# A change to a kernel

A Trainium2 kernel in raw Bass for eight cores. Each change is traced through the code before it is run; then its result is given, and at the end why.

## The inputs

From the reference program:

~~~python
kernel_name = 'mk_recurrent_d1_jaxref_4096_0382c7'
def setup_inputs(seed: int = 0):
    np.random.seed(seed)
    _w = jnp.asarray
    def _L0_attn_setup():
        import math
        import jax, jax.numpy as jnp
        import numpy as np
        NUM_HEADS = 32
        NUM_KV_HEADS = 8
        HEAD_DIM = 128
        ROPE_THETA = 10000.0
        def rotate_half(x):
            x1, x2 = jnp.split(x, 2, axis=-1)
            return jnp.concatenate((-x2, x1), axis=-1)
        def rope_cos_sin(seq_len, dim, dtype):
            pos = jnp.arange(seq_len, dtype=jnp.float32)[:, None]
            freqs = jnp.exp(-jnp.arange(0, dim, 2, dtype=jnp.float32) * (math.log(ROPE_THETA) / dim))
            ang = pos * freqs
            cos = jnp.concatenate([jnp.cos(ang), jnp.cos(ang)], axis=-1)
            sin = jnp.concatenate([jnp.sin(ang), jnp.sin(ang)], axis=-1)
            return (cos[:, None, :].astype(dtype), sin[:, None, :].astype(dtype))
        key = jax.random.key(seed)
        k1, k2, k3, k4, k5 = jax.random.split(key, 5)
        B, S, Hd = (1, 2048, 4096)
        kv_dim = NUM_KV_HEADS * HEAD_DIM
        s = 0.02
        return {'hidden_states': jax.random.normal(k1, (B, S, Hd), jnp.float32), 'Wq': jax.random.normal(k2, (Hd, Hd), jnp.float32) * s, 'Wk': jax.random.normal(k3, (kv_dim, Hd), jnp.float32) * s, 'Wv': jax.random.normal(k4, (kv_dim, Hd), jnp.float32) * s, 'Wo': jax.random.normal(k5, (Hd, Hd), jnp.float32) * s}
    _L0_attn_in = _L0_attn_setup()
    def _L0_ffn_setup():
        import jax, jax.numpy as jnp
        import numpy as np
        LORA_R = 16
        SCALE = 16.0 / np.sqrt(16.0)
        NUM_EXPERTS = 4
        TOP_K = 2
        IN_F = 4096
        OUT_F = 4096
        key = jax.random.key(seed)
        k_x, k_a, k_b, k_r = jax.random.split(key, 4)
        x = jax.random.normal(k_x, (2, 2048, IN_F), dtype=jnp.float32)
        A = jax.random.normal(k_a, (NUM_EXPERTS, LORA_R, IN_F), dtype=jnp.float32) * (1.0 / np.sqrt(IN_F))
        B = jax.random.normal(k_b, (NUM_EXPERTS, OUT_F, LORA_R), dtype=jnp.float32) * 0.02
        Wr = jax.random.normal(k_r, (NUM_EXPERTS, IN_F), dtype=jnp.float32) * 0.02
        return {'x': x, 'A': A, 'B': B, 'Wr': Wr}
    _L0_ffn_in = _L0_ffn_setup()
    _d = {
        "L0_attn_hidden_states": _L0_attn_in["hidden_states"],
        "L0_attn_Wq": _L0_attn_in["Wq"],
        "L0_attn_Wk": _L0_attn_in["Wk"],
        "L0_attn_Wv": _L0_attn_in["Wv"],
        "L0_attn_Wo": _L0_attn_in["Wo"],
        "L0_ffn_A": _L0_ffn_in["A"],
        "L0_ffn_B": _L0_ffn_in["B"],
        "L0_ffn_Wr": _L0_ffn_in["Wr"],
    }
    _x0 = _d["L0_attn_hidden_states"]
    _d["L0_attn_hidden_states"] = jax.random.normal(jax.random.fold_in(jax.random.key(seed), 1), (8, 2048, 4096), dtype=_x0.dtype)
    del _x0
    return _d
~~~

## The kernel

This version passes the check below. Parts that the changes do not touch are left out, as marked.

~~~python
import math
from contextlib import ExitStack
import numpy as np
import concourse.bass as bass
import concourse.mybir as mybir
from concourse.bass_utils import run_bass_kernel_spmd
F32 = mybir.dt.float32
BF16 = mybir.dt.bfloat16
AF = mybir.ActivationFunctionType
ALU = mybir.AluOpType
AX = mybir.AxisListType
S = 2048
H = 4096
NHB = H // 128
NQH = 32
NKV = 8
TC = 512
NC = S // TC
NOB = NQH + 2 * NKV
INV_H = 1.0 / H
ISD = 1.0 / math.sqrt(128.0)
OBS = [("K", 0, 0), ("V", 0, 0)]
for _g in range(NKV):
    OBS += [("Q", _g, 0), ("Q", _g, 1)]
    if _g + 1 < NKV:
        OBS += [("K", _g + 1, 0), ("Q", _g, 2), ("V", _g + 1, 0), ("Q", _g, 3)]
    else:
        OBS += [("Q", _g, 2), ("Q", _g, 3)]
PU = [(o, c) for c in range(NC) for o in (0, 1)] + [(o, c) for o in range(2, NOB) for c in range(NC)]
NPU = len(PU)
LAST_PU = {o: p for p, (o, c) in enumerate(PU)}
PU_OF = {(OBS[o], c): p for p, (o, c) in enumerate(PU)}
NSLOT = 4 * NPU
START = 2 * NC
def ob_block(ob):
    kind, g, n = ob
    return {"Q": 4 * g + n, "K": NQH + g, "V": NQH + NKV + g}[kind]
CHUNKS = []
for _h in range(NQH):
    for _i in range(16):
        if _i < 8:
            CHUNKS.append((_h, _i, 0, _i + 1, True))
        else:
            CHUNKS.append((_h, _i, 0, 8, False))
            CHUNKS.append((_h, _i, 1, _i + 1 - 8, True))
NCHK = len(CHUNKS)
HALVES = [(h, j, b) for h in range(NQH) for j in range(4) for b in range(1 if j < 2 else 2)]
HALF_OF = {x: n for n, x in enumerate(HALVES)}
UNITS = [(h, j) for h in range(NQH) for j in range(4)]
T_LAG = 3
EV_LAG = 4
FIRST_SLOT = 46
LAST_GROUP = 672
def slot_of(s):
    if s < LAST_GROUP:
        return FIRST_SLOT + s
    return FIRST_SLOT + LAST_GROUP + (2 * (s - LAST_GROUP)) // 3
STEPS = {}
for _s in range(NCHK + 8):
    STEPS.setdefault(slot_of(_s), []).append(_s)
LAST_CHUNK = {}
for _s, (_h, _i, _b, _n, _e) in enumerate(CHUNKS):
    LAST_CHUNK[(_h, _i // 4, _b)] = _s
    LAST_CHUNK[(_h, _i // 4)] = _s
PV_AT = {}
for _n, (_h, _j, _b) in enumerate(HALVES):
    PV_AT.setdefault(LAST_CHUNK[(_h, _j)] + EV_LAG + _b, []).append(_n)
OEV_AT = {}
for _u, (_h, _j) in enumerate(UNITS):
    OEV_AT.setdefault(LAST_CHUNK[(_h, _j)] + EV_LAG + (1 if _j < 2 else 2), []).append(_u)
OLOAD_AT = {}
for _c in range(NC):
    _u = min(u for s, us in OEV_AT.items() for u in us if slot_of(s) > 4 * (NPU - NC + _c + 1))
    OLOAD_AT.setdefault(_u, []).append(_c)
def on_scalar(s):
    return s % 2 == 1
MAX_CNT, MIN_CNT, EA_CNT, CMB_CNT = [], [], [], []
TEVD_CNT, TEVA_CNT = [], []
_mx = _mn = _ea = _cm = _td = _ta = 0
for _s, (_h, _i, _b, _n, _e) in enumerate(CHUNKS):
    _mx += 1
    _mn += _b
    _ea += _b
    if _e:
        _cm += 1 + _b
    if on_scalar(_s):
        _ta += 1
    else:
        _td += 1
    MAX_CNT.append(_mx)
    MIN_CNT.append(_mn)
    EA_CNT.append(_ea)
    CMB_CNT.append(_cm)
    TEVD_CNT.append(_td)
    TEVA_CNT.append(_ta)
ROPE_CNT, VT_CNT = [], []
_r = _v = 0
for _o, _c in PU:
    if OBS[_o][0] == "V":
        _v += 1
    else:
        _r += 1
    ROPE_CNT.append(_r)
    VT_CNT.append(_v)
NROPE, NVT = _r, _v
def build_nc():
    nc = bass.Bass("TRN2", target_bir_lowering=False)
    st = ExitStack()
    xC = nc.dram_tensor("xC", [NC, 128, NHB * TC], F32, kind="ExternalInput")
    xT = nc.dram_tensor("xT", [H, S], F32, kind="ExternalInput")
    Wblk = nc.dram_tensor("Wblk", [NOB, 128, 4096], F32, kind="ExternalInput")
    Wo_blk = nc.dram_tensor("Wo_blk", [32, 128, 4096], F32, kind="ExternalInput")
    aw_in = nc.dram_tensor("aw_blk", [128, NHB * 68], F32, kind="ExternalInput")
    bc_in = nc.dram_tensor("bcat", [64, 4096], F32, kind="ExternalInput")
    cn_in = nc.dram_tensor("consts", [128, 512], F32, kind="ExternalInput")
    cf_in = nc.dram_tensor("cf32", [128, 32], F32, kind="ExternalInput")
    tg_in = nc.dram_tensor("trig", [128, 4096], F32, kind="ExternalInput")
    outT = nc.dram_tensor("outT", [H, S], F32, kind="ExternalOutput")
    OTs = nc.dram_tensor("OTs", [NC, 128, NQH * TC], BF16, kind="Internal")
    M2s = nc.dram_tensor("M2s", [64, S], BF16, kind="Internal")
    def sem(name):
        return st.enter_context(nc.semaphore(name))
    def sb(ctx, name, shape, dt):
        return ctx.enter_context(nc.sbuf_tensor(name, shape, dt))
# ... lines 125 to 128 left out
    ident = const_sb[:, 0:128]
# ... lines 130 to 134 left out
    with ExitStack() as p1:
        trig = sb(p1, "trig_sb", [128, 2 * S], BF16)
        qraw = [sb(p1, f"qraw{i}", [128, TC], BF16) for i in range(2)]
        rot = sb(p1, "rot", [128, TC], BF16)
        kt0 = sb(p1, "kt0", [128, S], BF16)
        vt0 = sb(p1, "vt0", [128, 16, 128], BF16)
        negm = sb(p1, "negm", [128, 8], F32)
        shift = sb(p1, "shift", [128, 8], F32)
        den = sb(p1, "den", [128, 8], F32)
        ea = sb(p1, "ea", [128, 8], F32)
        dsum = sb(p1, "dsum", [128, 8], F32)
        rden = sb(p1, "rden", [128, 8], F32)
        with ExitStack() as p1b:
            kt1 = sb(p1b, "kt1", [128, S], BF16)
            vt1 = sb(p1b, "vt1", [128, 16, 128], BF16)
            qring = [sb(p1b, f"qring{i}", [128, TC], BF16) for i in range(8)]
            pr = [sb(p1b, f"pr{i}", [128, 1024], BF16) for i in range(4)]
            ptt = [sb(p1b, f"ptt{i}", [128, 8, TC], BF16) for i in range(2)]
            ost = [sb(p1b, f"ost{i}", [128, TC], BF16) for i in range(2)]
        with ExitStack() as p0:
            sq = [sb(p0, f"sq{i}", [128, 4096], BF16) for i in range(2)]
# ... lines 156 to 173 left out
    kt, vt = [kt0, kt1], [vt0, vt1]
# ... lines 175 to 180 left out
    def psums(*shapes):
        with ExitStack() as ps:
            return [ps.enter_context(nc.psum_tensor(n, s, d)) for n, s, d in shapes]
    pp0, pp1, ps0, ps1, p_pt, p_o = psums(
        ("pp0", [128, TC], F32), ("pp1", [128, TC], F32), ("ps0", [128, 1024], F32), ("ps1", [128, 1024], F32),
        ("p_pt", [128, 1024], BF16), ("p_o", [128, TC], F32))
    p_pr, p_s = [pp0, pp1], [ps0, ps1]
    _a, _b, sx0, sy0, sx1, sy1, p_g, p_aw = psums(
        ("pu0", [128, TC], F32), ("pu1", [128, TC], F32), ("sx0", [128, TC], F32), ("sy0", [128, TC], F32),
        ("sx1", [128, TC], F32), ("sy1", [128, TC], F32), ("p_g", [128, TC], F32), ("p_aw", [128, TC], F32))
# ... lines 191 to 205 left out
    s_proj, s_pev, s_rot, s_rope, s_vt, s_vev = (
        sem(n) for n in ("s_proj", "s_pev", "s_rot", "s_rope", "s_vt", "s_vev"))
    s_qk, s_max, s_min, s_exp, s_ea, s_sum2, s_rec, s_scale, s_t, s_tevd, s_teva, s_pv, s_oev = (
        sem(n) for n in ("s_qk", "s_max", "s_min", "s_exp", "s_ea", "s_sum2", "s_rec", "s_scale", "s_t", "s_tevd",
                         "s_teva", "s_pv", "s_oev"))
# ... lines 211 to 218 left out
    for t in range(4 * START, max(STEPS) + 1):
        if t in vt_at:
            pt_uses.append(("V", vt_at[t]))
        for s in STEPS.get(t, []):
            if 0 <= s - T_LAG < NCHK:
                pt_uses.append(("T", s - T_LAG))
    use_before = {u: (pt_uses[n - 1] if n else None) for n, u in enumerate(pt_uses)}
    def wait_transpose_bank(t, use):
        was = use_before[use]
        if was is None:
            return
        kind, k = was
        if kind == "V":
            t.wait_ge(s_vev, VT_CNT[k])
        elif on_scalar(k):
            t.wait_ge(s_teva, TEVA_CNT[k])
        else:
            t.wait_ge(s_tevd, TEVD_CNT[k])
    def pe_sums(t, c):
        if c >= 2:
            t.wait_ge(s_mv, 3 * (c - 1))
        for q in range(4):
            n = 4 * c + q
            t.wait_ge(s_sq, n + 1)
            for k in range(8):
                hb = 8 * q + k
                t.matmul(p_sx[c % 2][:], ones, xn[c][:, hb * TC:(hb + 1) * TC], start=(hb == 0), stop=(hb == NHB - 1))
                mm = t.matmul(p_sy[c % 2][:], ones, sq[n % 2][:, k * TC:(k + 1) * TC],
                              start=(hb == 0), stop=(hb == NHB - 1))
            mm.then_inc(s_sum, 1)
    def pe_quarter(t, p, k):
        o, c = PU[p]
        if k == 0:
            if c == 0:
                t.wait_ge(d_w[o % 2], 16 * (o // 2 + 1))
            if p < START and o == 0:
                t.wait_ge(s_xn, 8 * (c + 1))
            if p >= 2:
                t.wait_ge(s_pev, p - 1)
        for hb in range(8 * k, 8 * k + 8):
            mm = t.matmul(p_pr[p % 2][:], wg[o % 2][:, hb * 128:(hb + 1) * 128], xn[c][:, hb * TC:(hb + 1) * TC],
                          start=(hb == 0), stop=(hb == NHB - 1))
        if k == 3:
            mm.then_inc(s_proj, 1)
    def pe_transpose_v(t, p):
        t.wait_ge(s_pev, p + 1)
        wait_transpose_bank(t, ("V", p))
        for b in range(4):
            mm = t.transpose(p_pt[:, b * 128:(b + 1) * 128], qraw[p % 2][:, b * 128:(b + 1) * 128], ident)
        mm.then_inc(s_vt, 1)
    def pe_router(t, c):
        if c == 0:
            t.wait_ge(d_aw, 16)
        else:
            t.wait_ge(s_mid2, c)
        for hb in range(NHB):
            mm = t.matmul(p_aw[0:68, :], aw[:, hb * 68:(hb + 1) * 68], xn[c][:, hb * TC:(hb + 1) * TC],
                          start=(hb == 0), stop=(hb == NHB - 1))
        mm.then_inc(s_aw, 1)
    def pe_logits(t, c):
        t.wait_ge(s_lgt, c + 1)
        if c >= 1:
            t.wait_ge(s_vev, c)
        for b in range(4):
            mm = t.transpose(p_g[:, b * 4:(b + 1) * 4], lgt[0:4, b * 128:(b + 1) * 128], eye4)
        mm.then_inc(s_lgp, 1)
    def pe_gates(t, c):
        t.wait_ge(s_gch, 12 * (c + 1))
        for b in range(4):
            mm = t.matmul(p_g[0:64, b * 128:(b + 1) * 128], gx[:, b * 64:(b + 1) * 64], ident4, start=True, stop=True)
        mm.then_inc(s_gp, 1)
    def pe_start(t):
        t.wait_ge(d_const, 16)
        t.wait_ge(d_cf, 16)
        pe_sums(t, 0)
        pe_sums(t, 1)
        for c in range(NC):
            for k in range(4):
                pe_quarter(t, 2 * c, k)
            pe_router(t, c)
            pe_logits(t, c)
            for k in range(4):
                pe_quarter(t, 2 * c + 1, k)
            pe_gates(t, c)
            if c + 2 < NC:
                pe_sums(t, c + 2)
            t.wait_ge(s_g4, c + 1)
            pe_transpose_v(t, 2 * c + 1)
    def pe_scores(t, s):
        h, i, b, nb, end = CHUNKS[s]
        g, qi = h // 4, 4 * h + i // 4
        if s >= 2:
            t.wait_ge(s_exp, s - 1)
        if i % 4 == 0 and b == 0:
            t.wait_ge(s_rope, ROPE_CNT[PU_OF[(("Q", g, h % 4), i // 4)]])
        lhs = qring[qi % 8][:, (i % 4) * 128:(i % 4 + 1) * 128]
        n = nb * 128
        for x in range(0, n, 512):
            w = min(512, n - x)
            diag = end and x + w == n
            mm = t.matmul(p_s[s % 2][:, x:x + w], lhs, kt[g % 2][:, b * 1024 + x:b * 1024 + x + w],
                          start=True, stop=not diag)
            if diag:
                mm = t.matmul(p_s[s % 2][:, n - 128:n], ident, maskneg, start=False, stop=True)
        mm.then_inc(s_qk, 1)
    def pe_transpose(t, s):
        h, i, b, nb, end = CHUNKS[s]
        t.wait_ge(s_scale, s + 1)
        wait_transpose_bank(t, ("T", s))
        for k in range(nb):
            mm = t.transpose(p_pt[:, k * 128:(k + 1) * 128], pr[s % 4][:, k * 128:(k + 1) * 128], ident)
        mm.then_inc(s_t, 1)
    def pe_values(t, n):
        h, j, b = HALVES[n]
        g, u = h // 4, UNITS.index((h, j))
        last = LAST_CHUNK[(h, j, b)]
        before = last - 1 if j < 2 else last - 2
        for s in (before, last):
            if on_scalar(s):
                t.wait_ge(s_teva, TEVA_CNT[s])
            else:
                t.wait_ge(s_tevd, TEVD_CNT[s])
        if b == 0 and u >= 1:
            t.wait_ge(s_oev, u)
        if b == 0 and h % 4 == 0:
            t.wait_ge(s_vev, VT_CNT[PU_OF[(("V", g, 0), j)]])
        nkb = 4 * j + 4
        for kb in range(8 * b, min(nkb, 8 * b + 8)):
            v0 = max(0, kb - 4 * j) * 128
            mm = t.matmul(p_o[:, v0:TC], vt[g % 2][:, kb, :], ptt[n % 2][:, kb - 8 * b, v0:TC],
                          start=(kb == 0), stop=(kb == nkb - 1))
        mm.then_inc(s_pv, 1)
    def pe_output(t):
        t.wait_ge(s_oev, len(UNITS))
        t.wait_ge(s_exp, NCHK)
        t.wait_ge(d_bcat, 16)
        t.wait_ge(d_mids, 16)
        for nb in range(32):
            o = NOB + nb
            t.wait_ge(d_w[o % 2], 16 * (o // 2 + 1))
            for c in range(NC):
                k = 4 * nb + c
                if nb == 0:
                    t.wait_ge(d_o[2 * c], 16)
                    t.wait_ge(d_o[2 * c + 1], 16)
                if k >= 4:
                    t.wait_ge(s_mul, k - 3)
                t.matmul(p_dl[k % 4][:], bcat[0:64, nb * 128:(nb + 1) * 128], mids[0:64, c * TC:(c + 1) * TC],
                         start=True, stop=True).then_inc(s_dl, 1)
                for h in range(NQH):
                    mm = t.matmul(p_st[k % 4][:], wg[o % 2][:, h * 128:(h + 1) * 128], xn[c][:, h * TC:(h + 1) * TC],
                                  start=(h == 0), stop=(h == NQH - 1))
                mm.then_inc(s_st, 1)
    def pe_program(t):
        pe_start(t)
        for sl in range(4 * START, max(STEPS) + 1):
            if sl in vt_at:
                pe_transpose_v(t, vt_at[sl])
            if sl < NSLOT:
                pe_quarter(t, sl // 4, sl % 4)
            for s in STEPS.get(sl, []):
                if s < NCHK:
                    pe_scores(t, s)
                for n in PV_AT.get(s, []):
                    pe_values(t, n)
                if 0 <= s - T_LAG < NCHK:
                    pe_transpose(t, s - T_LAG)
        pe_output(t)
    def act_squares(a, c, quarters):
        for q in quarters:
            n = 4 * c + q
            a.wait_ge(d_x[n], 16)
            if n >= 2:
                a.wait_ge(s_sum, n - 1)
            a.activation(sq[n % 2][:], xn[c][:, 8 * q * TC:8 * (q + 1) * TC], AF.Square).then_inc(s_sq, 1)
    def act_rstd(a, c):
        a.wait_ge(s_mv, 3 * (c + 1))
        a.activation(lnv[:], var[:], AF.Ln, bias=EPS_c).then_inc(s_ln, 1)
        a.wait_ge(s_ln, c + 1)
        if c >= 2:
            a.wait_ge(s_xn, 8 * (c - 1))
        a.activation(rstd[c % 2][:], lnv[:], AF.Exp, scale=-0.5).then_inc(s_rstd, 1)
    def act_evict_projection(a, p):
        o, c = PU[p]
        a.wait_ge(s_proj, p + 1)
        if p >= 2:
            if OBS[PU[p - 2][0]][0] == "V":
                a.wait_ge(s_vt, VT_CNT[p - 2])
            else:
                a.wait_ge(s_rope, ROPE_CNT[p - 2])
        if OBS[o][0] == "Q":
            a.activation(qraw[p % 2][:], p_pr[p % 2][:], AF.Copy, scale=ISD).then_inc(s_pev, 1)
        else:
            a.copy(qraw[p % 2][:], p_pr[p % 2][:]).then_inc(s_pev, 1)
    def act_logits(a, c):
        a.wait_ge(s_aw, c + 1)
        if c >= 1:
            a.wait_ge(s_lgp, c)
        a.copy(lgt[0:4, :], p_aw[64:68, :]).then_inc(s_lgt, 1)
    def act_gate_exp(a, c):
        a.wait_ge(s_gch, 12 * c + 8)
        a.activation(dl[:], dl[:], AF.Exp).then_inc(s_gexp, 1)
    def act_gates(a, c):
        a.wait_ge(s_gp, c + 1)
        if c >= 1:
            a.wait_ge(s_mid2, c)
        a.copy(g4[:], p_g[0:64, :]).then_inc(s_g4, 1)
    def act_start(a):
        a.wait_ge(d_cf, 16)
# ... lines 428 to 430 left out
        act_rstd(a, 1)
        for c in range(NC):
            if c + 2 < NC:
                act_squares(a, c + 2, (0, 1))
            act_evict_projection(a, 2 * c)
# ... lines 436 to 438 left out
            act_gates(a, c)
            if c + 2 < NC:
                act_squares(a, c + 2, (2, 3))
                act_rstd(a, c + 2)
    def act_evict_transposed(a, s):
        h, i, b, nb, end = CHUNKS[s]
        n = HALF_OF[(h, i // 4, b)]
        a.wait_ge(s_t, s + 1)
        if n >= 2:
            a.wait_ge(s_pv, n - 1)
        r = i % 4
        a.copy(ptt[n % 2][:, 0:nb, r * 128:(r + 1) * 128], p_pt[:, 0:nb * 128]).then_inc(s_teva, 1)
    def act_exp(a, s):
        h, i, b, nb, end = CHUNKS[s]
        k = s % 8
        if b == 0:
            a.wait_ge(s_max, MAX_CNT[s])
            bias = negm[:, k:k + 1]
        else:
            a.wait_ge(s_min, MIN_CNT[s])
            bias = shift[:, k:k + 1]
        if s >= 4:
            a.wait_ge(s_t, s - 3)
        a.activation(pr[s % 4][:, 0:nb * 128], p_s[s % 2][:, 0:nb * 128], AF.Exp, bias=bias,
                     accum_out=den[:, k:k + 1]).then_inc(s_exp, 1)
        if b == 1:
            ka = (s - 1) % 8
            a.activation(ea[:, k:k + 1], negm[:, ka:ka + 1], AF.Exp, bias=bias, scale=-1.0).then_inc(s_ea, 1)
    def act_evict_o(a, u):
        h, j = UNITS[u]
        a.wait_ge(s_pv, HALF_OF[(h, j, 0 if j < 2 else 1)] + 1)
        if u >= 2:
            a.wait_ge(d_ost[u % 2], 16 * (u // 2))
        a.copy(ost[u % 2][:], p_o[:]).then_inc(s_oev, 1)
    def act_output(a):
        for k in range(128):
            a.wait_ge(s_dl, k + 1)
            if k >= 2:
                a.wait_ge(s_mul, k - 1)
            a.activation(gt3[k % 2][:], p_dl[k % 4][:], AF.Silu).then_inc(s_gate, 1)
    def act_program(a):
        act_start(a)
        for sl in range(4 * START, max(STEPS) + 1):
            if sl % 4 == 0 and START < sl // 4 <= NPU:
                act_evict_projection(a, sl // 4 - 1)
            for s in STEPS.get(sl, []):
                for u in OEV_AT.get(s, []):
                    act_evict_o(a, u)
                if 0 <= s - EV_LAG < NCHK and on_scalar(s - EV_LAG):
                    act_evict_transposed(a, s - EV_LAG)
                if s < NCHK:
                    act_exp(a, s)
        act_output(a)
    def dve_mean_var(v, c):
        v.wait_ge(s_sum, 4 * (c + 1))
        if c >= 1:
            v.wait_ge(s_ln, c)
        v.tensor_scalar(mean[:], p_sx[c % 2][:], INV_H, None, ALU.mult).then_inc(s_mv, 1)
        v.wait_ge(s_mv, 3 * c + 1)
        v.tensor_tensor(var[:], mean[:], mean[:], ALU.mult).then_inc(s_mv, 1)
        v.wait_ge(s_mv, 3 * c + 2)
        v.scalar_tensor_tensor(var[:], p_sy[c % 2][:], INV_H, var[:], ALU.mult, ALU.subtract).then_inc(s_mv, 1)
    def dve_normalise(v, c):
        v.wait_ge(s_rstd, c + 1)
        v.scalar_tensor_tensor(nmr[c % 2][:], mean[:], -1.0, rstd[c % 2][:], ALU.mult, ALU.mult).then_inc(s_nmr, 1)
        r_bc = bass.AP(rstd[c % 2], 0, [[TC, 128], [0, 4], [1, TC]])
        n_bc = bass.AP(nmr[c % 2], 0, [[TC, 128], [0, 4], [1, TC]])
        for q in range(8):
            x4 = bass.AP(xn[c], 4 * q * TC, [[NHB * TC, 128], [TC, 4], [1, TC]])
            v.tensor_tensor(x4, x4, r_bc, ALU.mult).then_inc(s_xm, 1)
            if q == 0:
                v.wait_ge(s_nmr, c + 1)
            v.wait_ge(s_xm, 8 * c + q + 1)
            v.tensor_tensor(x4, x4, n_bc, ALU.add).then_inc(s_xn, 1)
    def dve_rotate(v, p):
        o, c = PU[p]
        kind, g, n = OBS[o]
        r = ROPE_CNT[p] - 1
        cos = trig[:, c * TC:(c + 1) * TC]
        q = qraw[p % 2]
        v.wait_ge(s_pev, p + 1)
        if r >= 1:
            v.wait_ge(s_rope, r)
        v.tensor_tensor(rot[0:64, :], q[64:128, :], trig[64:128, S + c * TC:S + (c + 1) * TC], ALU.mult).then_inc(s_rot, 1)
        v.tensor_tensor(rot[64:128, :], q[0:64, :], trig[0:64, S + c * TC:S + (c + 1) * TC], ALU.mult).then_inc(s_rot, 1)
        v.wait_ge(s_rot, 3 * r + 2)
        v.tensor_tensor(q[:], q[:], cos, ALU.mult).then_inc(s_rot, 1)
        if kind == "Q":
            h = 4 * g + n
            dst = qring[(4 * h + c) % 8][:]
            if h >= 2:
                v.wait_ge(s_qk, LAST_CHUNK[(h - 2, c)] + 1)
        else:
            dst = kt[g % 2][:, c * TC:(c + 1) * TC]
            if g >= 2 and c == 0:
                v.wait_ge(s_qk, 96 * (g - 1))
        v.wait_ge(s_rot, 3 * r + 3)
        v.tensor_tensor(dst, q[:], rot[:], ALU.add).then_inc(s_rope, 1)
    def dve_evict_v(v, p):
        o, c = PU[p]
        g = OBS[o][1]
        v.wait_ge(s_vt, VT_CNT[p])
        if g >= 2 and c == 0:
            v.wait_ge(s_pv, 24 * (g - 1))
        v.tensor_copy(vt[g % 2][:, 4 * c:4 * c + 4, :], p_pt[:, 0:TC]).then_inc(s_vev, 1)
    def dve_router(v, c):
        n = 12 * c
        l_e = bass.AP(lg, 0, [[16, 128], [4, 4], [1, 4], [0, 4]])
        l_o = bass.AP(lg, 0, [[16, 128], [4, 4], [0, 4], [1, 4]])
        cmp4 = bass.AP(gcmp, 0, [[64, 128], [16, 4], [4, 4], [1, 4]])
        eq4 = bass.AP(geq, 0, [[64, 128], [16, 4], [4, 4], [1, 4]])
        tri4 = bass.AP(cf_sb, 8, [[32, 128], [0, 4], [1, 16]])
        eq3 = bass.AP(geq, 0, [[64, 128], [16, 4], [1, 16]])
        l3 = bass.AP(lg, 0, [[16, 128], [4, 4], [1, 4]])
        d3 = bass.AP(dl, 0, [[16, 128], [4, 4], [1, 4]])
        max_bc = bass.AP(gmax, 0, [[4, 128], [1, 4], [0, 4]])
        d_bc = bass.AP(dl, 0, [[16, 128], [1, 16], [0, 16]])
        rec_bc = bass.AP(grec, 0, [[4, 128], [1, 4], [0, 64]])
        gx3 = bass.AP(gx, 0, [[256, 128], [16, 16], [1, 16]])
        gx2 = bass.AP(gx, 0, [[256, 128], [64, 4], [1, 64]])
        v.wait_ge(s_lgp, c + 1)
        v.tensor_copy(lg[:], p_g[:, 0:16]).then_inc(s_gch, 1)
        v.wait_ge(s_gch, n + 1)
        v.tensor_tensor(cmp4, l_o, l_e, ALU.is_gt).then_inc(s_gch, 1)
        v.tensor_tensor(eq4, l_o, l_e, ALU.is_equal).then_inc(s_gch, 1)
        v.wait_ge(s_gch, n + 3)
        v.tensor_tensor(eq3, eq3, tri4, ALU.mult).then_inc(s_gch, 1)
        v.wait_ge(s_gch, n + 4)
        v.tensor_tensor(gcmp[:], gcmp[:], geq[:], ALU.add).then_inc(s_gch, 1)
        v.wait_ge(s_gch, n + 5)
        v.reduce_sum(rank[:], bass.AP(gcmp, 0, [[64, 128], [4, 16], [1, 4]]), AX.X).then_inc(s_gch, 1)
        v.reduce_max(gmax[:], l3, AX.X).then_inc(s_gch, 1)
        v.wait_ge(s_gch, n + 7)
        v.tensor_tensor(d3, l3, max_bc, ALU.subtract).then_inc(s_gch, 1)
        v.wait_ge(s_gexp, c + 1)
        v.scalar_tensor_tensor(dl[:], rank[:], 1.5, dl[:], ALU.is_lt, ALU.mult).then_inc(s_gch, 1)
        v.wait_ge(s_gch, n + 9)
        v.reduce_sum(gsum[:], d3, AX.X).then_inc(s_gch, 1)
        v.wait_ge(s_gch, n + 10)
        v.reciprocal(grec[:], gsum[:]).then_inc(s_gch, 1)
        v.wait_ge(s_gch, n + 11)
        d4 = bass.AP(dl, 0, [[16, 128], [4, 4], [1, 4], [0, 16]])
        r4 = bass.AP(grec, 0, [[4, 128], [1, 4], [0, 4], [0, 16]])
        g4d = bass.AP(gx, 0, [[256, 128], [64, 4], [16, 4], [1, 16]])
        if c >= 1:
            v.wait_ge(s_gp, c)
        v.tensor_tensor(g4d, d4, r4, ALU.mult).then_inc(s_gch, 1)
    def dve_mid(v, c):
        v.wait_ge(s_g4, c + 1)
        if c >= 1:
            v.wait_ge(d_mid2, 16 * c)
        v.tensor_tensor(mid2[:], p_aw[0:64, :], g4[:], ALU.mult).then_inc(s_mid2, 1)
    def dve_start(v):
        v.wait_ge(d_cf, 16)
# ... lines 593 to 595 left out
        dve_normalise(v, 1)
        v.wait_ge(d_trig, 16)
        for c in range(NC):
            dve_rotate(v, 2 * c)
            dve_router(v, c)
            dve_mid(v, c)
            if c + 2 < NC:
                dve_mean_var(v, c + 2)
            dve_evict_v(v, 2 * c + 1)
            if c + 2 < NC:
                dve_normalise(v, c + 2)
        v.wait_ge(d_mid2, 16 * NC)
    def dve_evict_transposed(v, s):
        h, i, b, nb, end = CHUNKS[s]
        n = HALF_OF[(h, i // 4, b)]
        v.wait_ge(s_t, s + 1)
        if n >= 2:
            v.wait_ge(s_pv, n - 1)
        r = i % 4
        v.tensor_copy(ptt[n % 2][:, 0:nb, r * 128:(r + 1) * 128], p_pt[:, 0:nb * 128]).then_inc(s_tevd, 1)
    def dve_scale(v, s):
        h, i, b, nb, end = CHUNKS[s]
        k, ka = s % 8, (s - 1) % 8
        v.wait_ge(s_exp, s + 1)
        total = den[:, k:k + 1]
        if b == 1:
            v.wait_ge(s_ea, EA_CNT[s])
            v.scalar_tensor_tensor(dsum[:, k:k + 1], den[:, ka:ka + 1], ea[:, k:k + 1], den[:, k:k + 1],
                                   ALU.mult, ALU.add).then_inc(s_sum2, 1)
            v.wait_ge(s_sum2, EA_CNT[s])
            total = dsum[:, k:k + 1]
        row = CMB_CNT[s] - EA_CNT[s]
        v.reciprocal(rden[:, k:k + 1], total).then_inc(s_rec, 1)
        v.wait_ge(s_rec, row)
        if b == 1:
            v.tensor_scalar(pr[(s - 1) % 4][:], pr[(s - 1) % 4][:], ea[:, k:k + 1], rden[:, k:k + 1],
                            ALU.mult, ALU.mult).then_inc(s_scale, 1)
        v.tensor_scalar(pr[s % 4][:, 0:nb * 128], pr[s % 4][:, 0:nb * 128], rden[:, k:k + 1], None,
                        ALU.mult).then_inc(s_scale, 1)
    def dve_max(v, s):
        h, i, b, nb, end = CHUNKS[s]
        k = s % 8
        v.wait_ge(s_qk, s + 1)
        v.tensor_reduce(negm[:, k:k + 1], p_s[s % 2][:, 0:nb * 128], AX.X, ALU.max, negate=True).then_inc(s_max, 1)
        if b == 1:
            v.wait_ge(s_max, MAX_CNT[s])
            v.tensor_tensor(shift[:, k:k + 1], negm[:, (s - 1) % 8:(s - 1) % 8 + 1], negm[:, k:k + 1],
                            ALU.min).then_inc(s_min, 1)
    def dve_output(v):
        for k in range(128):
            nb, c = k // 4, k % 4
            o3 = outst[nb % 2][:, c * TC:(c + 1) * TC]
            v.wait_ge(s_st, k + 1)
            v.wait_ge(s_gate, k + 1)
            if c == 0 and nb >= 2:
                v.wait_ge(d_out[nb % 2], 16 * (nb // 2))
            v.tensor_tensor(o3, p_st[k % 4][:], gt3[k % 2][:], ALU.mult).then_inc(s_mul, 1)
            v.wait_ge(s_mul, k + 1)
            if c == 0:
                v.wait_ge(d_xt[nb % 2], 16 * (nb // 2 + 1))
            v.tensor_tensor(o3, o3, xt3[nb % 2][:, c * TC:(c + 1) * TC], ALU.add).then_inc(s_out, 1)
    def dve_program(v):
        dve_start(v)
        for sl in range(4 * START, max(STEPS) + 1):
            if sl in vt_at:
                dve_evict_v(v, vt_at[sl])
            if sl % 4 == 0 and START < sl // 4 <= NPU and OBS[PU[sl // 4 - 1][0]][0] != "V":
                dve_rotate(v, sl // 4 - 1)
            for s in STEPS.get(sl, []):
                if 0 <= s - EV_LAG < NCHK and not on_scalar(s - EV_LAG):
                    dve_evict_transposed(v, s - EV_LAG)
                if 1 <= s <= NCHK and CHUNKS[s - 1][4]:
                    dve_scale(v, s - 1)
                if s < NCHK:
                    dve_max(v, s)
        dve_output(v)
    def pool_load_x(g, c):
        for q in range(4):
            g.dma_start(xn[c][:, 8 * q * TC:8 * (q + 1) * TC],
                        bass.AP(xC, c * 128 * NHB * TC + 8 * q * TC, [[NHB * TC, 128], [1, 8 * TC]])).then_inc(d_x[4 * c + q], 16)
    def pool_load_w(g, o):
        if o >= 2 and o - 2 < NOB:
            g.wait_ge(s_proj, LAST_PU[o - 2] + 1)
        if o - 2 >= NOB:
            g.wait_ge(s_st, 4 * (o - 2 - NOB + 1))
        if o < NOB:
            src = bass.AP(Wblk, ob_block(OBS[o]) * 128 * 4096, [[4096, 128], [1, 4096]])
        else:
            src = bass.AP(Wo_blk, (o - NOB) * 128 * 4096, [[4096, 128], [1, 4096]])
        g.dma_start(wg[o % 2][:], src).then_inc(d_w[o % 2], 16)
    def pool_program(g):
# ... lines 687 to 691 left out
        pool_load_w(g, 1)
        g.dma_start(trig[:], tg_in.ap()).then_inc(d_trig, 16)
        pool_load_x(g, 2)
        pool_load_x(g, 3)
        for o in range(2, NOB + 2):
            pool_load_w(g, o)
        g.wait_ge(s_rope, NROPE)
        g.wait_ge(s_pv, 24 * 7)
        g.dma_start(bcat[:], bc_in.ap()).then_inc(d_bcat, 16)
        for o in range(NOB + 2, NOB + 32):
            pool_load_w(g, o)
    def sp_load_o(y, c, h0, h1, d):
        y.dma_start(xn[c][:, h0 * TC:h1 * TC],
                    bass.AP(OTs, c * 128 * NQH * TC + h0 * TC, [[NQH * TC, 128], [1, (h1 - h0) * TC]])).then_inc(d, 16)
    def sp_store_o(y, u):
        h, j = UNITS[u]
        y.wait_ge(s_oev, u + 1)
        y.dma_start(bass.AP(OTs, j * 128 * NQH * TC + h * TC, [[NQH * TC, 128], [1, TC]]), ost[u % 2][:]).then_inc(d_ost[u % 2], 16)
    def sp_load_xt(y, nb):
        if nb >= 2:
            y.wait_ge(s_out, 4 * (nb - 1))
        y.dma_start(xt3[nb % 2][:], bass.AP(xT, nb * 128 * S, [[S, 128], [1, S]])).then_inc(d_xt[nb % 2], 16)
    def sp_program(y):
# ... lines 715 to 718 left out
        for u in range(len(UNITS)):
            for c in OLOAD_AT.get(u, []):
                y.wait_ge(s_proj, NPU - NC + c + 1)
                y.wait_ge(d_ost[0], 16 * 56)
                y.wait_ge(d_ost[1], 16 * 56)
# ... lines 724 to 732 left out
        for nb in range(32):
# ... lines 734 to 773 left out
    trig = np.zeros((128, 2 * S), f32)
# ... lines 775 to 800 left out
~~~

## The check

Each version is built for the chip and then run in the instruction-level simulator with its race detector on. The run must end, and the outputs must be finite and agree with the reference within bounds. A version can fail by a data race, a semaphore race, a deadlock, NaN or inf, wrong values, a read of memory that it has not written, or a refusal by the build. The simulator fills memory that was never written with NaN and refuses most reads of bytes that still belong to an earlier tile. The race detector takes semaphore waits and drains, with what follows from them, as order. Queue order serves between TensorE's matmuls and transposes, except in the row-tile case below; on another engine it does not order a compute instruction's write after an earlier compute instruction's read, whatever the distance. It also counts as data races, when nothing orders them, two engines on one PSUM bank and 32-partition quadrant, reads included; two matmuls from different row tiles of one tiling mode into one bank and quadrant; and two Pool instructions in which different Q7 cores both read or both write the same 16 partitions, the cores being counted from each operand's start partition. A wait on an engine's compute instruction covers its earlier compute instructions. Most reads of SBUF or PSUM bytes last written under another tensor's name are refused, padding included.

## Change 1, to the kernel above

~~~diff
--- before.py
+++ after.py
@@ -44,11 +44,12 @@
             CHUNKS.append((_h, _i, 0, 8, False))
             CHUNKS.append((_h, _i, 1, _i + 1 - 8, True))
 NCHK = len(CHUNKS)
-HALVES = [(h, j, b) for h in range(NQH) for j in range(4) for b in range(1 if j < 2 else 2)]
-HALF_OF = {x: n for n, x in enumerate(HALVES)}
 UNITS = [(h, j) for h in range(NQH) for j in range(4)]
-T_LAG = 3
-EV_LAG = 4
+SCALE_LAG = 2
+T_LAG = 4
+PV_LAG = 5
+NP = 6
+NPT = 3
 FIRST_SLOT = 46
 LAST_GROUP = 672
 def slot_of(s):
@@ -60,23 +61,17 @@
     STEPS.setdefault(slot_of(_s), []).append(_s)
 LAST_CHUNK = {}
 for _s, (_h, _i, _b, _n, _e) in enumerate(CHUNKS):
-    LAST_CHUNK[(_h, _i // 4, _b)] = _s
     LAST_CHUNK[(_h, _i // 4)] = _s
-PV_AT = {}
-for _n, (_h, _j, _b) in enumerate(HALVES):
-    PV_AT.setdefault(LAST_CHUNK[(_h, _j)] + EV_LAG + _b, []).append(_n)
-OEV_AT = {}
-for _u, (_h, _j) in enumerate(UNITS):
-    OEV_AT.setdefault(LAST_CHUNK[(_h, _j)] + EV_LAG + (1 if _j < 2 else 2), []).append(_u)
+OEV_AT = {LAST_CHUNK[x] + PV_LAG: u for u, x in enumerate(UNITS)}
 OLOAD_AT = {}
 for _c in range(NC):
-    _u = min(u for s, us in OEV_AT.items() for u in us if slot_of(s) > 4 * (NPU - NC + _c + 1))
+    _u = min(u for s, u in OEV_AT.items() if slot_of(s) > 4 * (NPU - NC + _c + 1))
     OLOAD_AT.setdefault(_u, []).append(_c)
 def on_scalar(s):
-    return s % 2 == 1
+    return CHUNKS[s][3] // 2
 MAX_CNT, MIN_CNT, EA_CNT, CMB_CNT = [], [], [], []
-TEVD_CNT, TEVA_CNT = [], []
-_mx = _mn = _ea = _cm = _td = _ta = 0
+TEVA_CNT = []
+_mx = _mn = _ea = _cm = _ta = 0
 for _s, (_h, _i, _b, _n, _e) in enumerate(CHUNKS):
     _mx += 1
     _mn += _b
@@ -85,13 +80,10 @@
         _cm += 1 + _b
     if on_scalar(_s):
         _ta += 1
-    else:
-        _td += 1
     MAX_CNT.append(_mx)
     MIN_CNT.append(_mn)
     EA_CNT.append(_ea)
     CMB_CNT.append(_cm)
-    TEVD_CNT.append(_td)
     TEVA_CNT.append(_ta)
 ROPE_CNT, VT_CNT = [], []
 _r = _v = 0
@@ -148,8 +140,8 @@
             kt1 = sb(p1b, "kt1", [128, S], BF16)
             vt1 = sb(p1b, "vt1", [128, 16, 128], BF16)
             qring = [sb(p1b, f"qring{i}", [128, TC], BF16) for i in range(8)]
-            pr = [sb(p1b, f"pr{i}", [128, 1024], BF16) for i in range(4)]
-            ptt = [sb(p1b, f"ptt{i}", [128, 8, TC], BF16) for i in range(2)]
+            pr = [sb(p1b, f"pr{i}", [128, 1024], BF16) for i in range(NP)]
+            ptt = [sb(p1b, f"ptt{i}", [128, 1024], BF16) for i in range(NPT)]
             ost = [sb(p1b, f"ost{i}", [128, TC], BF16) for i in range(2)]
         with ExitStack() as p0:
             sq = [sb(p0, f"sq{i}", [128, 4096], BF16) for i in range(2)]
@@ -230,10 +222,10 @@
         kind, k = was
         if kind == "V":
             t.wait_ge(s_vev, VT_CNT[k])
-        elif on_scalar(k):
-            t.wait_ge(s_teva, TEVA_CNT[k])
         else:
-            t.wait_ge(s_tevd, TEVD_CNT[k])
+            t.wait_ge(s_tevd, k + 1)
+            if on_scalar(k):
+                t.wait_ge(s_teva, TEVA_CNT[k])
     def pe_sums(t, c):
         if c >= 2:
             t.wait_ge(s_mv, 3 * (c - 1))
@@ -246,19 +238,19 @@
                 mm = t.matmul(p_sy[c % 2][:], ones, sq[n % 2][:, k * TC:(k + 1) * TC],
                               start=(hb == 0), stop=(hb == NHB - 1))
             mm.then_inc(s_sum, 1)
-    def pe_quarter(t, p, k):
+    def pe_eighth(t, p, k, x):
         o, c = PU[p]
-        if k == 0:
+        if k == 0 and x == 0:
             if c == 0:
                 t.wait_ge(d_w[o % 2], 16 * (o // 2 + 1))
             if p < START and o == 0:
                 t.wait_ge(s_xn, 8 * (c + 1))
             if p >= 2:
                 t.wait_ge(s_pev, p - 1)
-        for hb in range(8 * k, 8 * k + 8):
+        for hb in range(8 * k + 4 * x, 8 * k + 4 * x + 4):
             mm = t.matmul(p_pr[p % 2][:], wg[o % 2][:, hb * 128:(hb + 1) * 128], xn[c][:, hb * TC:(hb + 1) * TC],
                           start=(hb == 0), stop=(hb == NHB - 1))
-        if k == 3:
+        if k == 3 and x == 1:
             mm.then_inc(s_proj, 1)
     def pe_transpose_v(t, p):
         t.wait_ge(s_pev, p + 1)
@@ -294,11 +286,13 @@
         pe_sums(t, 1)
         for c in range(NC):
             for k in range(4):
-                pe_quarter(t, 2 * c, k)
+                pe_eighth(t, 2 * c, k, 0)
+                pe_eighth(t, 2 * c, k, 1)
             pe_router(t, c)
             pe_logits(t, c)
             for k in range(4):
-                pe_quarter(t, 2 * c + 1, k)
+                pe_eighth(t, 2 * c + 1, k, 0)
+                pe_eighth(t, 2 * c + 1, k, 1)
             pe_gates(t, c)
             if c + 2 < NC:
                 pe_sums(t, c + 2)
@@ -326,27 +320,23 @@
         t.wait_ge(s_scale, s + 1)
         wait_transpose_bank(t, ("T", s))
         for k in range(nb):
-            mm = t.transpose(p_pt[:, k * 128:(k + 1) * 128], pr[s % 4][:, k * 128:(k + 1) * 128], ident)
+            mm = t.transpose(p_pt[:, k * 128:(k + 1) * 128], pr[s % NP][:, k * 128:(k + 1) * 128], ident)
         mm.then_inc(s_t, 1)
-    def pe_values(t, n):
-        h, j, b = HALVES[n]
-        g, u = h // 4, UNITS.index((h, j))
-        last = LAST_CHUNK[(h, j, b)]
-        before = last - 1 if j < 2 else last - 2
-        for s in (before, last):
-            if on_scalar(s):
-                t.wait_ge(s_teva, TEVA_CNT[s])
-            else:
-                t.wait_ge(s_tevd, TEVD_CNT[s])
-        if b == 0 and u >= 1:
-            t.wait_ge(s_oev, u)
-        if b == 0 and h % 4 == 0:
-            t.wait_ge(s_vev, VT_CNT[PU_OF[(("V", g, 0), j)]])
-        nkb = 4 * j + 4
-        for kb in range(8 * b, min(nkb, 8 * b + 8)):
-            v0 = max(0, kb - 4 * j) * 128
-            mm = t.matmul(p_o[:, v0:TC], vt[g % 2][:, kb, :], ptt[n % 2][:, kb - 8 * b, v0:TC],
-                          start=(kb == 0), stop=(kb == nkb - 1))
+    def pe_values(t, s):
+        h, i, b, nb, end = CHUNKS[s]
+        g, j, r = h // 4, i // 4, i % 4
+        t.wait_ge(s_tevd, s + 1)
+        if on_scalar(s):
+            t.wait_ge(s_teva, TEVA_CNT[s])
+        if r == 0 and b == 0:
+            u = 4 * h + j
+            if u >= 1:
+                t.wait_ge(s_oev, u)
+            if h % 4 == 0:
+                t.wait_ge(s_vev, VT_CNT[PU_OF[(("V", g, 0), j)]])
+        for k in range(nb):
+            mm = t.matmul(p_o[:, r * 128:(r + 1) * 128], vt[g % 2][:, 8 * b + k, :], ptt[s % NPT][:, k * 128:(k + 1) * 128],
+                          start=(b == 0 and k == 0), stop=(end and k == nb - 1))
         mm.then_inc(s_pv, 1)
     def pe_output(t):
         t.wait_ge(s_oev, len(UNITS))
@@ -374,15 +364,21 @@
         for sl in range(4 * START, max(STEPS) + 1):
             if sl in vt_at:
                 pe_transpose_v(t, vt_at[sl])
-            if sl < NSLOT:
-                pe_quarter(t, sl // 4, sl % 4)
-            for s in STEPS.get(sl, []):
+            steps = STEPS.get(sl, [])
+            for n, s in enumerate(steps):
+                if 0 <= s - T_LAG < NCHK:
+                    pe_transpose(t, s - T_LAG)
+                if n == 0 and sl < NSLOT:
+                    pe_eighth(t, sl // 4, sl % 4, 0)
                 if s < NCHK:
                     pe_scores(t, s)
-                for n in PV_AT.get(s, []):
-                    pe_values(t, n)
-                if 0 <= s - T_LAG < NCHK:
-                    pe_transpose(t, s - T_LAG)
+                if 0 <= s - PV_LAG < NCHK:
+                    pe_values(t, s - PV_LAG)
+                if n == 0 and sl < NSLOT:
+                    pe_eighth(t, sl // 4, sl % 4, 1)
+            if not steps:
+                pe_eighth(t, sl // 4, sl % 4, 0)
+                pe_eighth(t, sl // 4, sl % 4, 1)
         pe_output(t)
     def act_squares(a, c, quarters):
         for q in quarters:
@@ -441,13 +437,11 @@
                 act_squares(a, c + 2, (2, 3))
                 act_rstd(a, c + 2)
     def act_evict_transposed(a, s):
-        h, i, b, nb, end = CHUNKS[s]
-        n = HALF_OF[(h, i // 4, b)]
+        n, m = CHUNKS[s][3] * 128, on_scalar(s) * 128
         a.wait_ge(s_t, s + 1)
-        if n >= 2:
-            a.wait_ge(s_pv, n - 1)
-        r = i % 4
-        a.copy(ptt[n % 2][:, 0:nb, r * 128:(r + 1) * 128], p_pt[:, 0:nb * 128]).then_inc(s_teva, 1)
+        if s >= NPT:
+            a.wait_ge(s_pv, s - NPT + 1)
+        a.copy(ptt[s % NPT][:, n - m:n], p_pt[:, n - m:n]).then_inc(s_teva, 1)
     def act_exp(a, s):
         h, i, b, nb, end = CHUNKS[s]
         k = s % 8
@@ -457,16 +451,15 @@
         else:
             a.wait_ge(s_min, MIN_CNT[s])
             bias = shift[:, k:k + 1]
-        if s >= 4:
-            a.wait_ge(s_t, s - 3)
-        a.activation(pr[s % 4][:, 0:nb * 128], p_s[s % 2][:, 0:nb * 128], AF.Exp, bias=bias,
+        if s >= NP:
+            a.wait_ge(s_t, s - NP + 1)
+        a.activation(pr[s % NP][:, 0:nb * 128], p_s[s % 2][:, 0:nb * 128], AF.Exp, bias=bias,
                      accum_out=den[:, k:k + 1]).then_inc(s_exp, 1)
         if b == 1:
             ka = (s - 1) % 8
             a.activation(ea[:, k:k + 1], negm[:, ka:ka + 1], AF.Exp, bias=bias, scale=-1.0).then_inc(s_ea, 1)
     def act_evict_o(a, u):
-        h, j = UNITS[u]
-        a.wait_ge(s_pv, HALF_OF[(h, j, 0 if j < 2 else 1)] + 1)
+        a.wait_ge(s_pv, LAST_CHUNK[UNITS[u]] + 1)
         if u >= 2:
             a.wait_ge(d_ost[u % 2], 16 * (u // 2))
         a.copy(ost[u % 2][:], p_o[:]).then_inc(s_oev, 1)
@@ -482,12 +475,12 @@
             if sl % 4 == 0 and START < sl // 4 <= NPU:
                 act_evict_projection(a, sl // 4 - 1)
             for s in STEPS.get(sl, []):
-                for u in OEV_AT.get(s, []):
-                    act_evict_o(a, u)
-                if 0 <= s - EV_LAG < NCHK and on_scalar(s - EV_LAG):
-                    act_evict_transposed(a, s - EV_LAG)
-                if s < NCHK:
-                    act_exp(a, s)
+                if 0 <= s - T_LAG < NCHK and on_scalar(s - T_LAG):
+                    act_evict_transposed(a, s - T_LAG)
+                if 0 <= s - 1 < NCHK:
+                    act_exp(a, s - 1)
+                if s in OEV_AT:
+                    act_evict_o(a, OEV_AT[s])
         act_output(a)
     def dve_mean_var(v, c):
         v.wait_ge(s_sum, 4 * (c + 1))
@@ -510,36 +503,42 @@
                 v.wait_ge(s_nmr, c + 1)
             v.wait_ge(s_xm, 8 * c + q + 1)
             v.tensor_tensor(x4, x4, n_bc, ALU.add).then_inc(s_xn, 1)
-    def dve_rotate(v, p):
+    def dve_rotate(v, p, part):
         o, c = PU[p]
         kind, g, n = OBS[o]
         r = ROPE_CNT[p] - 1
         cos = trig[:, c * TC:(c + 1) * TC]
         q = qraw[p % 2]
-        v.wait_ge(s_pev, p + 1)
-        if r >= 1:
-            v.wait_ge(s_rope, r)
-        v.tensor_tensor(rot[0:64, :], q[64:128, :], trig[64:128, S + c * TC:S + (c + 1) * TC], ALU.mult).then_inc(s_rot, 1)
-        v.tensor_tensor(rot[64:128, :], q[0:64, :], trig[0:64, S + c * TC:S + (c + 1) * TC], ALU.mult).then_inc(s_rot, 1)
-        v.wait_ge(s_rot, 3 * r + 2)
-        v.tensor_tensor(q[:], q[:], cos, ALU.mult).then_inc(s_rot, 1)
-        if kind == "Q":
-            h = 4 * g + n
-            dst = qring[(4 * h + c) % 8][:]
-            if h >= 2:
-                v.wait_ge(s_qk, LAST_CHUNK[(h - 2, c)] + 1)
+        if part == 0:
+            v.wait_ge(s_pev, p + 1)
+            if r >= 1:
+                v.wait_ge(s_rope, r)
+            v.tensor_tensor(rot[0:64, :], q[64:128, :], trig[64:128, S + c * TC:S + (c + 1) * TC],
+                            ALU.mult).then_inc(s_rot, 1)
+        elif part == 1:
+            v.tensor_tensor(rot[64:128, :], q[0:64, :], trig[0:64, S + c * TC:S + (c + 1) * TC],
+                            ALU.mult).then_inc(s_rot, 1)
+        elif part == 2:
+            v.wait_ge(s_rot, 3 * r + 2)
+            v.tensor_tensor(q[:], q[:], cos, ALU.mult).then_inc(s_rot, 1)
         else:
-            dst = kt[g % 2][:, c * TC:(c + 1) * TC]
-            if g >= 2 and c == 0:
-                v.wait_ge(s_qk, 96 * (g - 1))
-        v.wait_ge(s_rot, 3 * r + 3)
-        v.tensor_tensor(dst, q[:], rot[:], ALU.add).then_inc(s_rope, 1)
+            if kind == "Q":
+                h = 4 * g + n
+                dst = qring[(4 * h + c) % 8][:]
+                if h >= 2:
+                    v.wait_ge(s_qk, LAST_CHUNK[(h - 2, c)] + 1)
+            else:
+                dst = kt[g % 2][:, c * TC:(c + 1) * TC]
+                if g >= 2 and c == 0:
+                    v.wait_ge(s_qk, 96 * (g - 1))
+            v.wait_ge(s_rot, 3 * r + 3)
+            v.tensor_tensor(dst, q[:], rot[:], ALU.add).then_inc(s_rope, 1)
     def dve_evict_v(v, p):
         o, c = PU[p]
         g = OBS[o][1]
         v.wait_ge(s_vt, VT_CNT[p])
         if g >= 2 and c == 0:
-            v.wait_ge(s_pv, 24 * (g - 1))
+            v.wait_ge(s_pv, 96 * (g - 1))
         v.tensor_copy(vt[g % 2][:, 4 * c:4 * c + 4, :], p_pt[:, 0:TC]).then_inc(s_vev, 1)
     def dve_router(v, c):
         n = 12 * c
@@ -596,7 +595,8 @@
         dve_normalise(v, 1)
         v.wait_ge(d_trig, 16)
         for c in range(NC):
-            dve_rotate(v, 2 * c)
+            for part in range(4):
+                dve_rotate(v, 2 * c, part)
             dve_router(v, c)
             dve_mid(v, c)
             if c + 2 < NC:
@@ -606,13 +606,11 @@
                 dve_normalise(v, c + 2)
         v.wait_ge(d_mid2, 16 * NC)
     def dve_evict_transposed(v, s):
-        h, i, b, nb, end = CHUNKS[s]
-        n = HALF_OF[(h, i // 4, b)]
+        m = (CHUNKS[s][3] - on_scalar(s)) * 128
         v.wait_ge(s_t, s + 1)
-        if n >= 2:
-            v.wait_ge(s_pv, n - 1)
-        r = i % 4
-        v.tensor_copy(ptt[n % 2][:, 0:nb, r * 128:(r + 1) * 128], p_pt[:, 0:nb * 128]).then_inc(s_tevd, 1)
+        if s >= NPT:
+            v.wait_ge(s_pv, s - NPT + 1)
+        v.tensor_copy(ptt[s % NPT][:, 0:m], p_pt[:, 0:m]).then_inc(s_tevd, 1)
     def dve_scale(v, s):
         h, i, b, nb, end = CHUNKS[s]
         k, ka = s % 8, (s - 1) % 8
@@ -628,9 +626,9 @@
         v.reciprocal(rden[:, k:k + 1], total).then_inc(s_rec, 1)
         v.wait_ge(s_rec, row)
         if b == 1:
-            v.tensor_scalar(pr[(s - 1) % 4][:], pr[(s - 1) % 4][:], ea[:, k:k + 1], rden[:, k:k + 1],
+            v.tensor_scalar(pr[(s - 1) % NP][:], pr[(s - 1) % NP][:], ea[:, k:k + 1], rden[:, k:k + 1],
                             ALU.mult, ALU.mult).then_inc(s_scale, 1)
-        v.tensor_scalar(pr[s % 4][:, 0:nb * 128], pr[s % 4][:, 0:nb * 128], rden[:, k:k + 1], None,
+        v.tensor_scalar(pr[s % NP][:, 0:nb * 128], pr[s % NP][:, 0:nb * 128], rden[:, k:k + 1], None,
                         ALU.mult).then_inc(s_scale, 1)
     def dve_max(v, s):
         h, i, b, nb, end = CHUNKS[s]
@@ -659,15 +657,19 @@
         for sl in range(4 * START, max(STEPS) + 1):
             if sl in vt_at:
                 dve_evict_v(v, vt_at[sl])
-            if sl % 4 == 0 and START < sl // 4 <= NPU and OBS[PU[sl // 4 - 1][0]][0] != "V":
-                dve_rotate(v, sl // 4 - 1)
-            for s in STEPS.get(sl, []):
-                if 0 <= s - EV_LAG < NCHK and not on_scalar(s - EV_LAG):
-                    dve_evict_transposed(v, s - EV_LAG)
-                if 1 <= s <= NCHK and CHUNKS[s - 1][4]:
-                    dve_scale(v, s - 1)
+            rotated = sl // 4 - 1 if START < sl // 4 <= NPU and OBS[PU[sl // 4 - 1][0]][0] != "V" else None
+            steps = STEPS.get(sl, [])
+            for n, s in enumerate(steps):
+                if 0 <= s - T_LAG < NCHK:
+                    dve_evict_transposed(v, s - T_LAG)
+                if 0 <= s - SCALE_LAG < NCHK and CHUNKS[s - SCALE_LAG][4]:
+                    dve_scale(v, s - SCALE_LAG)
+                if n == 0 and rotated is not None:
+                    dve_rotate(v, rotated, sl % 4)
                 if s < NCHK:
                     dve_max(v, s)
+            if not steps and rotated is not None:
+                dve_rotate(v, rotated, sl % 4)
         dve_output(v)
     def pool_load_x(g, c):
         for q in range(4):
@@ -696,7 +698,7 @@
         for o in range(2, NOB + 2):
             pool_load_w(g, o)
         g.wait_ge(s_rope, NROPE)
-        g.wait_ge(s_pv, 24 * 7)
+        g.wait_ge(s_pv, 96 * 7)
         g.dma_start(bcat[:], bc_in.ap()).then_inc(d_bcat, 16)
         for o in range(NOB + 2, NOB + 32):
             pool_load_w(g, o)
~~~

### Trace

1. The diff, in order.
- Constants: HALVES and EV_LAG go; SCALE_LAG 2, T_LAG 4, PV_LAG 5, NP 6, NPT 3 arrive. OEV_AT maps one step to one unit.
- `on_scalar(s)` becomes `CHUNKS[s][3] // 2`, a count of blocks; TEVD_CNT goes.
- `pr` has 6 buffers; `ptt` has 3 of [128, 1024].
- `wait_transpose_bank` waits s_tevd k+1, plus s_teva.
- `pe_quarter` becomes `pe_eighth`; `pe_values` runs per chunk into 128 columns of p_o; s_pv counts chunks.
- The PE loop is reordered.
- ACT: `act_evict_transposed` copies the upper blocks; `act_exp` runs one step later; `act_evict_o` goes last.
- DVE: `dve_rotate` is cut into four parts, one per slot; `dve_evict_transposed` copies the lower blocks for every chunk; `dve_scale` runs a step later.
- s_pv thresholds go from 24 to 96 per group.

2. Space: `ptt` goes from 2·8 KiB to 3·2 KiB, and `pr` from 4·2 to 6·2 KiB. The sum shrinks by 6 KiB per partition, so room is not at issue.

3. Counts. Chunks per head: 8 + 8·2 = 24, so NCHK = 768 and a group of four heads is 96 chunks. `s_pv, 96 * (g - 1)` and `96 * 7` match one increment per chunk. s_tevd rises once per chunk because `dve_evict_transposed` has no condition in the loop; m = nb − nb//2 is at least 1. s_teva rises only where nb//2 > 0, as TEVA_CNT counts. These agree.

4. `pr` reuse: exp(s) writes pr[s % 6] after `a.wait_ge(s_t, s - NP + 1)`, so transpose s−6 has read it. `ptt` reuse: both copies into ptt[s % 3] wait s_pv ≥ s−2, meaning values(s−3) is complete. Both are closed by those waits.

5. p_o accumulation: the group for rows r opens with `b == 0 and k == 0` and closes at `end`. In a unit with j ≥ 2 chunks run (i,0),(i,1), then the next i, so groups in the bank are sequential, in disjoint columns. A later start clears the bank's bits, but the earlier group is finished and its data stay. Values are sound. The eviction of p_o waits s_pv for the last chunk of the unit, and the next unit's first chunk waits s_oev ≥ u.

6. The transposed eviction. p_pt is `("p_pt", [128, 1024], BF16)`: 1024·2 = 2048 bytes, exactly one bank, all four quadrants. For chunk s = 1, (h 0, i 1, nb 2): on_scalar = 1. ACT: `a.copy(ptt[s % NPT][:, n - m:n], p_pt[:, n - m:n])` reads columns 128:256. DVE: `v.tensor_copy(ptt[s % NPT][:, 0:m], p_pt[:, 0:m])` reads columns 0:128. The columns differ, the bank does not. Is there an order between the two? ACT waits s_t ≥ 2; DVE waits s_t ≥ 2; s < 3, so neither waits s_pv. Both start from the same increment.

7. Could an indirect chain order them? At step 5 ACT has earlier issued exp(3), then the copy of chunk 1, then exp(4), which waits s_max 5; dve_max(4) belongs to DVE step 4, before DVE's copy. DVE at step 5 runs its copy first, then scale(3), which waits s_exp 4, from exp(3), earlier than ACT's copy. No wait on either engine before its copy follows from the other's copy: s_tevd and s_teva are awaited by PE alone. Later, s = 3 (nb 4): ACT reads 256:512, DVE 0:256, and the s_pv ≥ 1 they share concerns chunk 0. A middle chunk, nb 8: halves 512:1024 and 0:512, again side by side. The former code sent each chunk whole to one engine and gated the next transpose on it, which kept the bank to one reader. The Trainium skill, on PSUM, states that ScalarE reading and VectorE reading one bank and quadrant collide even at disjoint columns. The check counts this as a data race, and it is present from chunk 1, slot 47 + 4 = 51.

8. Rotation slots. `rotated = sl // 4 - 1` holds for four slots, with part `sl % 4`; s_rope rises only in part 3. For Q(0,3): OBS index 7, p = 28 for c = 0, so parts run in slots 116..119. Head 3 starts at s = 72, slot 46 + 72 = 118. There PE scores(72) waits `ROPE_CNT[28]`, which part 3 at slot 119 supplies. DVE at slot 118 runs part 2, then `dve_max(72)`, waiting s_qk ≥ 73, which only scores(72) gives. DVE cannot reach slot 119. That is a cycle: PE waits on DVE, DVE on PE.

9. Earlier heads: Q(0,1), p = 12, is rotated in slots 52..55 and head 1 begins at slot 70. Q(0,2), p = 20, is rotated in 84..87 and head 2 begins at 94. No stall precedes slot 118.

10. Remaining places. Scores(s) needs exp(s−2), issued by ACT at step s−1; transpose(s−4) needs scale, whose pair partner ran at step s−1 at the latest. Slots without steps are 32..45, all below NSLOT, so the bare `pe_eighth` calls keep a legal p. The operands of the halves are legal: 2-byte PSUM reads into SBUF.

11. Weighing: two faults are certain on every schedule. The unordered ACT and DVE reads of p_pt's bank arise at chunk 1, around slot 51; the rope cycle stops the run only at chunk 72, slot 118. The bank conflict is met about 67 slots earlier, so a data race is the forecast, with a hang as the alternative if races are reported only at the end.

Verdict before the run: it fails with a data race (chance of passing: 2 in 100).

### Result

The version failed with a data race.

~~~text
PsumBankConflict: PSUM bank conflict (core 0): DVE READ(p_pt) and the earlier Activation READ(p_pt) both use PSUM bank 6, partitions 0-31, and nothing orders them: the earlier instruction is Activation instruction #53 and engine DVE is only synchronized with Activation instructions through #51.
Prior Instruction I-26870 : ACT TensorCopy out=[dt.bfloat16@ptt1_set+128:[[1024, 128], [1, 128]]] in=[dt.bfloat16@p_pt_set+128:[[1024, 128], [1, 128]]]  update:S[s_teva]++1
Current Instruction I-33165 : DVE TensorCopy out=[dt.bfloat16@ptt1_set:[[1024, 128], [1, 128]]] in=[dt.bfloat16@p_pt_set:[[1024, 128], [1, 128]]]  update:S[s_tevd]++1
~~~

## Trying a fix

Steps 6 and 7 found this: Activation #53 copies chunk 1's columns 128:256 and DVE its columns 0:128, both in bank 6. A wait for DVE's `s_tevd` in ACT's copy orders them and keeps the split. Step 8's rope cycle is mended too.

~~~diff
--- before.py
+++ after.py
@@ -440,4 +440,5 @@
         n, m = CHUNKS[s][3] * 128, on_scalar(s) * 128
         a.wait_ge(s_t, s + 1)
+        a.wait_ge(s_tevd, s + 1)
         if s >= NPT:
             a.wait_ge(s_pv, s - NPT + 1)
@@ -522,5 +523,4 @@
             v.wait_ge(s_rot, 3 * r + 2)
             v.tensor_tensor(q[:], q[:], cos, ALU.mult).then_inc(s_rot, 1)
-        else:
             if kind == "Q":
                 h = 4 * g + n
~~~

DVE adds one to `s_tevd` per chunk, so s + 1 names its copy of chunk s; the next transpose waits for both copies. DVE's copy waits for nothing ACT issues later, so no cycle arises. The last rotation add moves from slot 119 to 118, ahead of `dve_max(72)`; the other late units, c 1 and 2, gain the same slot in each group. Left-out waits on `s_pv`, whose unit changed, remain the main risk. Chance of passing: 83 in 100.

The patched version passed the check.

The patched version passed, though it was not run on a chip. The patch cures the race and keeps the split, but gives up overlap of the two `p_pt` copies. Parts 2 and 3 of a rotation now share a slot, against one part per slot. Neither hunk ran alone, so the pass does not prove that the second was needed. "in each group": those units were late only in groups 0 to 6. The fear about left-out `s_pv` waits was a guess.

## Why change 1 failed

The deciding rule is the PSUM page's in the Trainium skill: two engines on one bank and quadrant collide, reads and disjoint columns included. Before the change one engine copied each chunk.

For the second hunk the rule is queue order: an engine cannot reach an instruction that stands behind one of its own waits.

On a chip, overlapping copies would be harmed: that page measured ScalarE and VectorE reads raising the collision error and mostly returning wrong data.

The trace in hindsight. The forecast was right. Steps 6 and 7 decided it, and the result settles the doubt over whether a race or a hang would be reported.

The cycle of step 8 holds on recount, but no run showed it: Q(0,3) at c = 0 is p = 28, rotated in slots 116 to 119, while scores(72) stands in slot 118. The kernel before the change rotated whole at slot 116. In the patched version the last part stands in slot 118, ahead of `dve_max(72)`, so that cycle is gone.

To carry over. When an eviction from PSUM is split between ScalarE and VectorE, check whether both halves lie in one bank and quadrant; disjoint columns and read-only access do not separate them; one copy has to be ordered after the other, for example by a wait or by a chain of waits through a third engine.
